# A change to a kernel

A Trainium2 kernel in raw Bass. Each change is traced through the code before it is run; then its result is given, and at the end why.

## The inputs

From the reference program:

~~~python
kernel_name = 'mk_flamingo_gated_d4_seqx_r4_9e7516'
~~~

The reference program's inputs, by name, type and shape:

~~~text
x: float32 [8, 112, 1024]
ctx_4096: float32 [8, 375, 1024]
g_xattn: float32 [4]
g_ffn: float32 [4]
L0_xattn_Wq: float32 [1536, 1024]
L0_xattn_Wk: float32 [384, 1024]
L0_xattn_Wv: float32 [384, 1024]
L0_xattn_Wo: float32 [1024, 1536]
L0_ffn_qweight: int8 [1024, 1024]
L0_ffn_wparams: float32 [1024]
L0_ffn_bias: float32 [1024]
L1_xattn_Wq: float32 [1024, 1024]
L1_xattn_bq: float32 [1024]
L1_xattn_Wk: float32 [1024, 1024]
L1_xattn_bk: float32 [1024]
L1_ffn_Wq: float32 [64, 1024]
L1_ffn_Wr: float32 [48, 64]
L1_ffn_aux_keys: float32 [256, 64]
L1_ffn_aux_values: float32 [256, 1024]
L1_ffn_Wvd: float32 [64, 1024]
L1_ffn_Wvu: float32 [1024, 64]
L1_ffn_Wu1: float32 [256, 1024]
L1_ffn_bu1: float32 [256]
L1_ffn_Wu2: float32 [1, 256]
L1_ffn_bu2: float32 [1]
L1_ffn_gate_w1: float32 []
L1_ffn_gate_bias: float32 []
L1_ffn_log_rel: float32 [256]
L2_xattn_Wq: float32 [1024, 1024]
L2_xattn_Wk: float32 [1024, 256]
L2_xattn_Wv: float32 [1024, 256]
L2_xattn_Wo: float32 [1024, 1024]
L2_ffn_w_gate_up: float32 [8192, 1024]
L2_ffn_w_down: float32 [1024, 4096]
L3_xattn_affine_w: float32 [16]
L3_xattn_affine_b: float32 [1]
L3_ffn_gate_w: float32 [8, 1024]
L3_ffn_lora_A: float32 [8, 64, 1024]
L3_ffn_lora_B: float32 [8, 1024, 64]
~~~

## The kernel

This version passes the check below. Parts that the changes do not touch are left out, as marked.

~~~python
from contextlib import ExitStack
import concourse.bass as bass
from concourse import mybir
F32 = mybir.dt.float32
BF16 = mybir.dt.bfloat16
FP8 = mybir.dt.float8e4
I8 = mybir.dt.int8
U32 = mybir.dt.uint32
ALU = mybir.AluOpType
ACT = mybir.ActivationFunctionType
AX = mybir.AxisListType.X
B, Q, D = 8, 112, 1024
CTX = 375
P = 128
KC = D // P
PAIRS = B // 2
CT = 125
CTILES = CTX // CT
# ... lines 19 to 24 left out
        self.full = [ctx.enter_context(nc.semaphore(f"bank_full{k}")) for k in range(8)]
        self.free = [ctx.enter_context(nc.semaphore(f"bank_free{k}")) for k in range(8)]
# ... lines 27 to 36 left out
    def tile(self, name):
        return self.banks.tile[self.at[name][0]]
    def full(self, name):
        return self.banks.full[self.at[name][0]]
    def free(self, name):
        return self.banks.free[self.at[name][0]]
    def count(self, name, turn):
        k, n = self.at[name]
        return turn * self.per[k] + (self.start[k] + n + 1)
class Scope:
# ... lines 47 to 50 left out
    def sb(self, name, shape, dt=F32):
        return self.ctx.enter_context(self.nc.sbuf_tensor(f"{self.stage}_{name}", shape, dt))
    def sem(self, name):
        self.sems.append(self.nc.alloc_semaphore(f"{self.stage}_{name}"))
        return self.sems[-1]
# ... lines 56 to 67 left out
def fold(w):
    return w.rearrange("(k p) n -> p k n", p=P)
# ... lines 70 to 73 left out
        block = ctx.enter_context(nc.Block())
        @block.sync
        def _(sp):
            sp.dma_start(C.ident[:], masks["ident"]).then_inc(loaded, 16)
            sp.dma_start(C.gates[:, 0:4], rows(g_xattn, P)).then_inc(loaded, 16)
            sp.dma_start(C.gates[:, 4:8], rows(g_ffn, P)).then_inc(loaded, 16)
        @block.scalar
        def _(act):
            act.wait_ge(loaded, 48)
            act.activation(C.gates[:], C.gates[:], ACT.Tanh)
        @block.vector
        def _(dve):
            dve.wait_ge(loaded, 48)
            dve.tensor_copy(C.identb[:], C.ident[:])
        @block.tensor
        def _(pe):
            for k in range(8):
                pe.sem_inc(banks.free[k], 1)
def stream_x(sp, x, x_in, x_out, x_loaded, x_done, x_stored):
    for s in range(2):
        sp.dma_start(x[:, s, :], x_in[s]).then_inc(x_loaded[s], 16)
    def store(b, p, s):
        sp.wait_ge(x_done, b + 1)
        sp.dma_start(x_out[b], x[:, s, :]).then_inc(x_stored[s], 16)
        sp.wait_ge(x_stored[s], p * 16 + 16)
    with sp.Fori(0, PAIRS - 1) as p:
        for s in range(2):
            store(p * 2 + s, p, s)
            sp.dma_start(x[:, s, :], x_in[p * 2 + (s + 2)]).then_inc(x_loaded[s], 16)
    for s in range(2):
        store(B - 2 + s, PAIRS - 1, s)
# ... lines 105 to 139 left out
        s_ = Scope(nc, ctx, "qffn")
# ... lines 141 to 143 left out
        bi = s_.sb("bias", [Q, D])
# ... lines 145 to 155 left out
        x_loaded = [s_.sem(f"x_loaded{i}") for i in range(2)]
        x_stored = [s_.sem(f"x_stored{i}") for i in range(2)]
        q_ready, qT_ready, y_ready, x_done = s_.sem("q_ready"), s_.sem("qT_ready"), s_.sem("y_ready"), s_.sem("x_done")
        part_done = s_.sem("part_done")
        rows_scaled = s_.sem("rows_scaled")
        turns = Turns(banks, [(("T", s), s) for s in range(2)]
                      + [(("y", s, n), 2 + 2 * s + n) for s in range(2) for n in range(2)], PAIRS)
        block = ctx.enter_context(nc.Block())
        @block.sync
        def _(sp):
            sp.dma_start(w8[:].bitcast(U32), fold(qweightT)).then_inc(w_loaded, 16)
            sp.dma_start(wp[:], rows(wparams, Q)).then_inc(rows_loaded, 16)
            sp.dma_start(bi[:], rows(bias, Q)).then_inc(rows_loaded, 16)
            stream_x(sp, x, x_in, x_out, x_loaded, x_done, x_stored)
# ... lines 170 to 233 left out
        def _(pool):
            pool.wait_ge(rows_loaded, 32)
            gp = C.gates[0:Q, gate:gate + 1]
            for v in (wp, bi):
                pool.tensor_scalar(v[:], v[:], gp, 1.0, ALU.mult, ALU.mult).then_inc(rows_scaled, 1)
            pool.wait_ge(rows_scaled, 2)
            with pool.Fori(0, PAIRS) as p:
                for s in range(2):
                    pool.wait_ge(y_ready, p * 2 + (s + 1))
                    pool.tensor_tensor(y[:, s, :], y[:, s, :], wp[:], ALU.mult)
                    pool.tensor_tensor(x[:, s, :], x[:, s, :], bi[:], ALU.add).then_inc(part_done, 1)
                    pool.wait_ge(part_done, p * 2 + (s + 1))
                    pool.tensor_tensor(x[:, s, :], x[:, s, :], y[:, s, :], ALU.add).then_inc(x_done, 1)
def turn_rows(pe, C, turns, src, name, s, p, n=2):
    for h in range(n):
        t = (name, s, h)
        pe.wait_ge(turns.free(t), turns.count(t, p))
        for k in range(4):
            c = (4 * h + k) * P
            mm = pe.transpose(turns.tile(t)[:, k * Q:(k + 1) * Q], src[:, c:c + P], C.ident[0:Q, 0:Q])
        mm.then_inc(turns.full(t), 1)
def copy_turned(act, turns, dst, name, s, p, ready, n=2):
    for h in range(n):
        t = (name, s, h)
        act.wait_ge(turns.full(t), turns.count(t, p))
        act.activation(dst[:, 4 * h:4 * h + 4, :], turns.tile(t)[:, 0:4 * Q].rearrange("p (k q) -> p k q", k=4),
                       ACT.Copy).then_inc(turns.free(t), 1)
    act.drain().then_inc(ready, 1)
def project(pe, turns, lhsT, w, name, s, p, n=2):
# ... lines 263 to 269 left out
def plain_attention(nc, C, banks, gate, x_in, x_out, A):
    SCALE = float(D) ** -0.5
    with ExitStack() as ctx:
        s_ = Scope(nc, ctx, "plain")
        wq, wk = s_.sb("wq", [P, KC, D]), s_.sb("wk", [P, KC, D])
# ... lines 275 to 278 left out
        cT, cN = s_.sb("ctxT", [P, 2, KC, CTX]), s_.sb("ctx", [CT, 2, CTILES, D])
        pr, pT = s_.sb("probs", [Q, 2, CTX]), s_.sb("probsT", [CT, 2, CTILES, Q])
        nmax, rsum, coef = (s_.sb(n, [Q, 2, 1]) for n in ("nmax", "rsum", "coef"))
        qbk, total = s_.sb("qbk", [Q, 2, 1]), s_.sb("total", [Q, 2, 1])
        norm = Norm(s_, 2)
        wq_loaded, wk_loaded, b_loaded = s_.sem("wq_loaded"), s_.sem("wk_loaded"), s_.sem("b_loaded")
        x_loaded = [s_.sem(f"x_loaded{i}") for i in range(2)]
        x_stored = [s_.sem(f"x_stored{i}") for i in range(2)]
        ctx_loaded = [s_.sem(f"ctx_loaded{i}") for i in range(2)]
        ctx_free = [s_.sem(f"ctx_free{i}") for i in range(2)]
        z_ready, zT_ready, q_ready, qT_ready, t_ready, tT_ready = (
            s_.sem(n) for n in ("z_ready", "zT_ready", "q_ready", "qT_ready", "t_ready", "tT_ready"))
        max_ready, probs_ready, pT_ready, x_done = (
            s_.sem(n) for n in ("max_ready", "probs_ready", "pT_ready", "x_done"))
        order = []
# ... lines 294 to 296 left out
        turns = Turns(banks, order, PAIRS)
        block = ctx.enter_context(nc.Block())
        @block.sync
        def _(sp):
            sp.dma_start(wq[:], fold(A["L1_xattn_WqT"])).then_inc(wq_loaded, 16)
            sp.dma_start(wk[:], fold(A["L1_xattn_Wk"])).then_inc(wk_loaded, 16)
            stream_x(sp, x, x_in, x_out, x_loaded, x_done, x_stored)
        @block.gpsimd
        def _(pool):
            pool.dma_start(bq[:], rows(A["L1_xattn_bq"], Q)).then_inc(b_loaded, 16)
            pool.dma_start(bk[:], A["L1_xattn_bk"]).then_inc(b_loaded, 16)
            with pool.Fori(0, PAIRS) as p:
                for s in range(2):
                    pool.wait_ge(ctx_free[s], p + 1)
                    pool.dma_start(cT[:, s], A["ctxT"][p * 2 + s].rearrange("(k p) n -> p k n", p=P)).then_inc(ctx_loaded[s], 16)
                    pool.dma_start(cN[:, s], A["ctx_4096"][p * 2 + s].rearrange("(t p) n -> p t n", p=CT)).then_inc(ctx_loaded[s], 16)
# ... lines 313 to 361 left out
        def _(act):
            with act.Fori(0, PAIRS) as p:
# ... lines 364 to 371 left out
                for s in range(2):
                    t = ("S", s, 0)
                    act.wait_ge(max_ready, p * 2 + (s + 1))
                    act.activation(pr[:, s, :], turns.tile(t)[0:Q, 0:CTX], ACT.Exp, bias=nmax[:, s, :], scale=SCALE,
                                   accum_out=rsum[:, s, :])
# ... lines 377 to 430 left out
def memory_ffn(nc, C, banks, gate, x_in, x_out, A):
    BOT, RDIM, NSLOT, HU = 64, 48, 256, 256
    TAU_LOW, TAU_HIGH, EARLY_EXIT = 0.5, 2.0, 0.05
    with ExitStack() as ctx:
        s_ = Scope(nc, ctx, "mem")
# ... lines 436 to 449 left out
        nmax, rsum, coef, var_z, log_var, learned, unsure, keep = (
            s_.sb(n, [Q, 2]) for n in ("nmax", "rsum", "coef", "var_z", "log_var", "learned", "unsure", "keep"))
# ... lines 452 to 456 left out
        x_loaded = [s_.sem(f"x_loaded{i}") for i in range(2)]
        x_stored = [s_.sem(f"x_stored{i}") for i in range(2)]
# ... lines 459 to 461 left out
        max_ready, w_ready, wT_ready, v_ready, x_done = (
            s_.sem(n) for n in ("max_ready", "w_ready", "wT_ready", "v_ready", "x_done"))
        prep = Turns(banks, [("lsum", 0), ("rk", 1), ("av", 2)], 1)
        turns = Turns(banks, [(("zT", s, h), 2 * s + h) for s in range(2) for h in range(2)]
                      + [("query", 4), ("hid", 5), ("rq", 6), ("learned", 7)]
                      + [(("scores", s), s) for s in range(2)] + [(("wT", s), 2 + s) for s in range(2)] + [("v", 4)]
                      + [(("o", s, h), (5, 6, 7, 0)[2 * s + h]) for s in range(2) for h in range(2)], PAIRS)
# ... lines 469 to 473 left out
        block = ctx.enter_context(nc.Block())
        @block.sync
        def _(sp):
            with sp.Fori(0, PAIRS) as p:
                for s in range(2):
                    sp.wait_ge(pre_free[s], p + 1)
                    sp.dma_start(x[:, s, :], x_in[p * 2 + s]).then_inc(pre_loaded[s], 16)
            for s in range(2):
                sp.wait_ge(pre_free[s], PAIRS + 1)
            stream_x(sp, x, x_in, x_out, x_loaded, x_done, x_stored)
        @block.gpsimd
        def _(pool):
            for dst, src in weights:
                pool.dma_start(dst[:], src).then_inc(w_loaded, 16)
# ... lines 488 to 554 left out
        def _(act):
# ... lines 556 to 564 left out
            with act.Fori(0, PAIRS) as p:
# ... lines 566 to 573 left out
                for c in range(2):
                    act.activation(hidT[:, c, :], turns.tile("hid")[:, c * 2 * Q:(c + 1) * 2 * Q], ACT.Gelu_apprx_tanh,
                                   bias=bu1[:, c:c + 1])
# ... lines 577 to 686 left out
def experts_ffn(nc, C, banks, gate, x_in, x_out, A):
    NE, RANK = 8, 64
    R = NE * RANK
    with ExitStack() as ctx:
        s_ = Scope(nc, ctx, "moe")
# ... lines 692 to 697 left out
        nmax, both = s_.sb("nmax", [Q, 2]), s_.sb("both", [Q, 2])
# ... lines 699 to 701 left out
        x_loaded = [s_.sem(f"x_loaded{i}") for i in range(2)]
        x_stored = [s_.sem(f"x_stored{i}") for i in range(2)]
        z_ready, zT_ready, max_ready, prob_ready, h_ready, hT_ready, x_done, numbered = (
            s_.sem(n) for n in ("z_ready", "zT_ready", "max_ready", "prob_ready", "h_ready", "hT_ready", "x_done", "numbered"))
        turns = Turns(banks, [(("zT", s, i), 4 * s + i) for s in range(2) for i in range(2)]
                      + [((n, s), 4 * s + i) for n, i in (("gate", 2), ("h", 3)) for s in range(2)]
                      + [(("hT", s, 0), 4 * s) for s in range(2)]
                      + [(("o", s, i), 4 * s + 1 + i) for s in range(2) for i in range(2)], PAIRS)
        weights = [(aT, fold(A["L3_lora_AT"])), (bT, fold(A["L3_lora_BT"])), (gT, fold(A["L3_ffn_gate_wT"]))]
        block = ctx.enter_context(nc.Block())
        @block.sync
        def _(sp):
            stream_x(sp, x, x_in, x_out, x_loaded, x_done, x_stored)
        @block.gpsimd
        def _(pool):
            pool.iota(number[:], pattern=[[1, NE]], base=0, channel_multiplier=0,
                      allow_small_or_imprecise_dtypes=True).then_inc(numbered, 1)
            for dst, src in weights:
                pool.dma_start(dst[:], src).then_inc(w_loaded, 16)
# ... lines 721 to 742 left out
        def _(act):
            with act.Fori(0, PAIRS) as p:
                for s in range(2):
                    norm.root(act, s, p * 2 + s)
                for s in range(2):
                    copy_turned(act, turns, zT[:, s], "zT", s, p, zT_ready)
                for s in range(2):
                    t = ("gate", s)
                    act.wait_ge(max_ready, p * 2 + (s + 1))
                    act.activation(prob[:, s, :], turns.tile(t)[0:Q, 0:NE], ACT.Exp, bias=nmax[:, s:s + 1]).then_inc(turns.free(t), 1)
                    act.drain().then_inc(prob_ready, 1)
                for s in range(2):
                    copy_turned(act, turns, hT[:, s], "hT", s, p, hT_ready, n=1)
# ... lines 756 to 805 left out
def latent_attention(nc, C, banks, gate, x_in, x_out, A, nearest):
    H, KV, HD = 16, 4, 96
    G = H // KV
    S = CTX + Q
    DK, DQ = KV * HD, H * HD
    OC = DQ // P
    SCALE = float(HD) ** -0.5
    KT = [(k * CT, CT) for k in range(CTILES)] + [(CTX, Q)]
    with ExitStack() as ctx:
        s_ = Scope(nc, ctx, "latent")
        wk, wv = s_.sb("wk", [P, KC, DK]), s_.sb("wv", [P, KC, DK])
        wq, wo = s_.sb("wq", [P, KC, DQ]), s_.sb("wo", [P, OC, D])
        x, z = s_.sb("x", [Q, 2, D]), s_.sb("z", [Q, D])
        hT = s_.sb("hT", [P, KC, S])
        kT, v = s_.sb("kT", [HD, KV, S]), s_.sb("v", [P, 4, DK])
        q, qT = s_.sb("q", [Q, DQ]), s_.sb("qT", [HD, H, Q])
        pr, pT = s_.sb("probs", [Q, 2, S]), s_.sb("probsT", [P, 2, 4, Q])
        o, oT = q, s_.sb("oT", [P, OC, Q])
        y = z
        nmax, rsum = s_.sb("nmax", [Q, H]), s_.sb("rsum", [Q, H])
# ... lines 826 to 829 left out
        wk_loaded, wv_loaded, wq_loaded, wo_loaded = (s_.sem(n) for n in ("wk_loaded", "wv_loaded", "wq_loaded", "wo_loaded"))
        x_loaded = [s_.sem(f"x_loaded{i}") for i in range(2)]
        x_stored = [s_.sem(f"x_stored{i}") for i in range(2)]
        hT_free, ctx_loaded, xy_free, xy_loaded = (s_.sem(n) for n in ("hT_free", "ctx_loaded", "xy_free", "xy_loaded"))
# ... lines 834 to 837 left out
        max_ready, probs_ready, pT_ready, heads_done, o_ready, oT_ready, y_ready, x_done = (
            s_.sem(n) for n in ("max_ready", "probs_ready", "pT_ready", "heads_done", "o_ready", "oT_ready", "y_ready", "x_done"))
        groups = ([("v", i) for i in range(CTILES)] + [("zT", 0, i) for i in range(2)] + [("v", 3)]
                  + [("k", i) for i in range(KV)] + [("q", i) for i in range(3)] + [("qT", i) for i in range(4)])
        order = [(g, i % 4) for i, g in enumerate(groups)]
# ... lines 843 to 850 left out
        turns = Turns(banks, order, B)
        block = ctx.enter_context(nc.Block())
        @block.sync
        def _(sp):
            def load_x(b, s):
                sp.dma_start(x[:, s, :], x_in[b]).then_inc(x_loaded[s], 16)
            def load_rest(b):
                sp.wait_ge(hT_free, b + 1)
                sp.dma_start(hT[:, :, 0:CTX], A["ctxT"][b].rearrange("(k p) n -> p k n", p=P)).then_inc(ctx_loaded, 16)
# ... lines 860 to 863 left out
            with sp.Fori(0, PAIRS) as p:
                for s in range(2):
                    sp.wait_ge(x_stored[s], p * 16 + 16)
                    load_x(p * 2 + s, s)
                    load_rest(p * 2 + s)
            for s in range(2):
                sp.wait_ge(x_stored[s], 16 * PAIRS + 16)
            sp.wait_ge(rank_stored, 16 * B + 16)
        @block.gpsimd
        def _(pool):
            for s in range(2):
                pool.sem_inc(x_stored[s], 16)
            pool.sem_inc(rank_stored, 16)
            pool.dma_start(wv[:], fold(A["L0_xattn_WvT"])).then_inc(wv_loaded, 16)
            pool.dma_start(wk[:], fold(A["L0_xattn_WkT"])).then_inc(wk_loaded, 16)
            pool.dma_start(wq[:], fold(A["L0_xattn_WqT"])).then_inc(wq_loaded, 16)
            pool.dma_start(wo[:], fold(A["L0_xattn_WoT"])).then_inc(wo_loaded, 16)
            with pool.Fori(0, PAIRS) as p:
                for s in range(2):
                    pool.wait_ge(y_ready, p * 2 + (s + 1))
                    pool.tensor_tensor(x[:, s, :], x[:, s, :], y[:], ALU.add).then_inc(x_done, 1)
        @block.tensor
        def _(pe):
# ... lines 887 to 892 left out
            def sequence(b):
                pe.wait_ge(ctx_loaded, b * 16 + 16)
# ... lines 895 to 903 left out
                pe.wait_ge(wq_loaded, 16)
                for i in range(3):
                    fill(("q", i), b, lambda k: hT[:, k, CTX:S], lambda k: wq[:, k, i * 512:(i + 1) * 512], Q, 512, KC)
                for i in range(4):
                    t = ("qT", i)
                    pe.wait_ge(q_ready, b * 3 + min(3, (i * 4 * HD + 4 * HD - 1) // 512 + 1))
# ... lines 910 to 916 left out
                for step in range(H + 3):
# ... lines 918 to 925 left out
                    if 0 <= h < H:
                        t = ("pT", h)
                        pe.wait_ge(probs_ready, b * H + (h + 1))
# ... lines 929 to 933 left out
                    if h >= 0:
                        t = ("o", h // G)
                        pe.wait_ge(pT_ready, b * H + (h + 1))
# ... lines 937 to 941 left out
                        mm.then_inc(turns.full(t) if h % G == G - 1 else heads_done, 1)
                for i in range(3):
                    t = ("oT", i)
                    pe.wait_ge(o_ready, b * KV + min(KV, (i * 512 + 511) // (G * HD) + 1))
# ... lines 946 to 950 left out
                pe.wait_ge(oT_ready, b + 1)
                pe.wait_ge(wo_loaded, 16)
# ... lines 953 to 956 left out
        def squares(act, t):
            act.activation(near[:], xy[:, 0, :], ACT.Square, bias=here[:, 0, t:t + 1])
            act.activation(far[:], xy[:, 1, :], ACT.Square, bias=here[:, 1, t:t + 1]).then_inc(sq_ready, 1)
        @block.scalar
        def _(act):
            with act.Fori(0, PAIRS) as p:
                for s in range(2):
# ... lines 964 to 972 left out
                    def empty(t, dst, src, scale=1.0):
                        act.wait_ge(turns.full(t), turns.count(t, b))
                        act.activation(dst, src, ACT.Copy, scale=scale).then_inc(turns.free(t), 1)
                    norm.root(act, 0, b)
                    for i in range(CTILES):
                        empty(("v", i), v[0:CT, i, :], turns.tile(("v", i))[0:CT, 0:DK])
                        if i < 2:
                            distances()
                    copy_turned(act, turns, hT[:, :, CTX:S], "zT", 0, b, zT_ready)
                    empty(("v", 3), v[0:Q, 3, :], turns.tile(("v", 3))[0:Q, 0:DK])
                    act.drain().then_inc(v_ready, 1)
                    for i in range(KV):
                        empty(("k", i), kT[:, i, :], turns.tile(("k", i))[0:HD, 0:S])
                        distances()
                    act.drain().then_inc(kT_ready, 1)
                    for i in range(3):
                        empty(("q", i), q[:, i * 512:(i + 1) * 512], turns.tile(("q", i))[0:Q, :], scale=SCALE)
# ... lines 990 to 992 left out
                    act.sem_inc(hT_free, 1)
                    for i in range(4):
                        empty(("qT", i), qT[:, 4 * i:4 * i + 4, :],
                              turns.tile(("qT", i))[0:HD, 0:4 * Q].rearrange("p (j q) -> p j q", j=4))
                        act.drain().then_inc(qT_ready, 1)
                    for h in range(H):
                        t = ("S", h)
                        act.wait_ge(max_ready, b * H + (h + 1))
                        if h >= 2:
                            act.wait_ge(turns.full(("pT", h - 2)), turns.count(("pT", h - 2), b))
                        act.activation(pr[:, h % 2, :], turns.tile(t)[0:Q, 0:S], ACT.Exp, bias=nmax[:, h:h + 1],
                                       accum_out=rsum[:, h:h + 1]).then_inc(turns.free(t), 1)
                        act.drain().then_inc(probs_ready, 1)
# ... lines 1006 to 1008 left out
                    for i in range(3):
                        empty(("oT", i), oT[:, 4 * i:4 * i + 4, :],
                              turns.tile(("oT", i))[:, 0:4 * Q].rearrange("p (j q) -> p j q", j=4))
                    act.drain().then_inc(oT_ready, 1)
                    for i in range(2):
                        empty(("y", i), y[:, i * 512:(i + 1) * 512], turns.tile(("y", i))[0:Q, :],
                              scale=C.gates[0:Q, gate:gate + 1])
                    act.drain().then_inc(y_ready, 1)
                    act.wait_ge(x_done, b + 1)
                    act.dma_start(x_out[b], x[:, s, :]).then_inc(x_stored[s], 16)
        @block.vector
        def _(dve):
            dve.sem_inc(hT_free, 1)
            dve.sem_inc(xy_free, 1)
            dve.sem_inc(sq_free, 1)
            with dve.Fori(0, PAIRS) as p:
                for s in range(2):
                    b = p * 2 + s
                    dve.wait_ge(x_loaded[s], p * 16 + 16)
# ... lines 1028 to 1045 left out
                    dve.sem_inc(xy_free, 1)
                    dve.sem_inc(rank_ready, 1)
                    for step in range(H + 3):
                        h = step
                        if h < H:
                            t = ("S", h)
                            dve.wait_ge(turns.full(t), turns.count(t, b))
                            dve.tensor_reduce(nmax[:, h:h + 1], turns.tile(t)[0:Q, 0:S], AX, ALU.max, negate=True)\
                               .then_inc(max_ready, 1)
                        h = step - 2
                        if 0 <= h < H:
                            t = ("pT", h)
                            dve.wait_ge(turns.full(t), turns.count(t, b))
                            if h >= 2:
# ... lines 1060 to 1062 left out
                                else:
                                    dve.wait_ge(heads_done, b * (H - KV) + (g - g // G + 1))
                            dve.tensor_copy(pT[0:CT, h % 2, 0:3, :], turns.tile(t)[0:CT, 0:3 * Q].rearrange("p (k q) -> p k q", k=3))
                            dve.tensor_copy(pT[0:Q, h % 2, 3, :], turns.tile(t)[0:Q, 3 * Q:4 * Q]).then_inc(turns.free(t), 1)
                            dve.drain().then_inc(pT_ready, 1)
                        h = step - 3
                        if h >= 0 and h % G == G - 1:
                            g = h // G
                            t = ("o", g)
                            dve.reciprocal(rsum[:, g * G:(g + 1) * G], rsum[:, g * G:(g + 1) * G])
                            dve.drain()
                            dve.wait_ge(turns.full(t), turns.count(t, b))
                            dve.tensor_tensor(o[:, g * G * HD:(g + 1) * G * HD].rearrange("q (h d) -> q h d", h=G),
                                              turns.tile(t)[0:Q, 0:G * HD].rearrange("q (h d) -> q h d", h=G),
                                              rsum[:, g * G:(g + 1) * G].unsqueeze(2).broadcast_to([Q, G, HD]), ALU.mult)\
                               .then_inc(turns.free(t), 1)
                            dve.drain().then_inc(o_ready, 1)
def grouped_attention(nc, C, banks, gate, x_in, x_out, A):
    HD, QUADS = 32, 8
    DKV = 256
    SCALE = float(HD) ** -0.5
    with ExitStack() as ctx:
        s_ = Scope(nc, ctx, "grouped")
        wq, wo = s_.sb("wq", [P, KC, D]), s_.sb("wo", [P, KC, D])
        wk, wv = s_.sb("wk", [P, KC, DKV]), s_.sb("wv", [P, KC, DKV])
# ... lines 1088 to 1095 stand in the diff
        x_loaded = [s_.sem(f"x_loaded{i}") for i in range(2)]
        x_stored = [s_.sem(f"x_stored{i}") for i in range(2)]
        ctx_loaded = [s_.sem(f"ctx_loaded{i}") for i in range(2)]
# ... lines 1099 to 1134 stand in the diff
            def fill(t, b, lhsT, rhs, m, n, chunks):
                pe.wait_ge(turns.free(t), turns.count(t, b))
                for k in range(chunks):
                    mm = pe.matmul(turns.tile(t)[0:m, 0:n], lhsT(k), rhs(k), start=(k == 0), stop=(k == chunks - 1))
                mm.then_inc(turns.full(t), 1)
            with pe.Fori(0, PAIRS) as p:
                for s in range(2):
                    b = p * 2 + s
                    pe.wait_ge(ctx_loaded[s], p * 16 + 16)
                    for i in range(2):
                        fill(("k", i), b, lambda k: wk[:, k, i * P:(i + 1) * P], lambda k: cT[:, s, k, :], P, CTX, KC)
                    for i in range(CTILES):
                        fill(("v", i), b, lambda k: cT[:, s, k, i * CT:(i + 1) * CT], lambda k: wv[:, k, :], CT, DKV, KC)
                    pe.wait_ge(z_ready, b + 1)
                    turn_rows(pe, C, turns, z, "zT", 0, b)
                    pe.wait_ge(zT_ready, b + 1)
                    pe.wait_ge(wq_loaded, 16)
                    project(pe, turns, zT, wq, "q", 0, b)
                    pe.wait_ge(q_ready, b + 1)
# ... lines 1154 to 1160 stand in the diff
                                t = ("S", m, j)
                                r = slice(j * HD, (j + 1) * HD)
# ... lines 1163 to 1192 stand in the diff
        def _(act):
            with act.Fori(0, PAIRS) as p:
                for s in range(2):
                    b = p * 2 + s
                    def empty(t, dst, src, scale=1.0):
                        act.wait_ge(turns.full(t), turns.count(t, b))
                        act.activation(dst, src, ACT.Copy, scale=scale).then_inc(turns.free(t), 1)
                    norm.root(act, 0, b)
                    for i in range(2):
                        empty(("k", i), kT[:, i, :], turns.tile(("k", i))[:, 0:CTX])
                    for i in range(CTILES):
                        empty(("v", i), v[:, i, :], turns.tile(("v", i))[0:CT, 0:DKV])
                    act.drain().then_inc(kv_ready, 1)
                    act.sem_inc(ctx_free[s], 1)
                    copy_turned(act, turns, zT, "zT", 0, b, zT_ready)
                    for i in range(2):
                        empty(("q", 0, i), q[:, i * 512:(i + 1) * 512], turns.tile(("q", 0, i))[0:Q, :], scale=SCALE)
                    act.drain().then_inc(q_ready, 1)
                    copy_turned(act, turns, qT, "qT", 0, b, qT_ready)
                    def last_tile(m):
                        t = ("pT", m, 2)
                        act.wait_ge(turns.full(t), turns.count(t, b))
                        if m >= 2:
                            if m == 5:
                                act.wait_ge(turns.full(("o", 0)), turns.count(("o", 0), b))
                            else:
# ... lines 1219 to 1239 stand in the diff
                for s in range(2):
                    b = p * 2 + s
# ... lines 1242 to 1248 stand in the diff
                                t = ("S", m, j)
# ... lines 1250 to 1256 stand in the diff
                                    dve.wait_ge(turns.full(("o", 0)), turns.count(("o", 0), b))
                                else:
                                    dve.wait_ge(heads_done, b * 6 + (m - 1 - (m > 5)))
                            for k in range(2):
                                t = ("pT", m, k)
# ... lines 1262 to 1279 stand in the diff
                        dve.wait_ge(turns.full(t), turns.count(t, b))
                        dve.scalar_tensor_tensor(out=x[:, s, c], in0=turns.tile(t)[0:Q, :], scalar=C.gates[0:Q, gate:gate + 1],
                                                 in1=x[:, s, c], op0=ALU.mult, op1=ALU.add).then_inc(turns.free(t), 1)
                    dve.drain().then_inc(x_done, 1)
def quantise_weights(nc, C, banks, wall, scales, codes):
    with ExitStack() as ctx:
        s_ = Scope(nc, ctx, "weights")
        W = 4096
        raw, q, code = s_.sb("raw", [P, 2, W]), s_.sb("q", [P, 2, W], BF16), s_.sb("code", [P, 2, W], FP8)
        scale, rscale = s_.sb("scale", [P, 2, 4]), s_.sb("rscale", [P, 2, 4])
        raw_loaded = [s_.sem(f"raw_loaded{i}") for i in range(2)]
        code_stored = [s_.sem(f"code_stored{i}") for i in range(2)]
        raw_free, q_ready, code_ready = s_.sem("raw_free"), s_.sem("q_ready"), s_.sem("code_ready")
        passed = s_.sem("passed")
        NGU, NU = 16, wall.shape[0]
        turns = Turns(banks, [((s, i), 4 * s + i) for s in range(2) for i in range(4)], NU // 2)
        block = ctx.enter_context(nc.Block())
        @block.sync
        def _(sp):
            with sp.Fori(0, NU // 2) as p:
                for s in range(2):
                    sp.wait_ge(raw_free, p * 2 + (s + 1))
                    sp.dma_start(raw[:, s, :], wall[p * 2 + s]).then_inc(raw_loaded[s], 16)
        @block.vector
        def _(dve):
            dve.sem_inc(raw_free, 2)
            def units(first, last, n):
                with dve.Fori(first // 2, last // 2) as p:
                    for s in range(2):
# ... lines 1309 to 1316 left out
                        dve.reciprocal(rscale[:, s, 0:n], scale[:, s, 0:n])
# ... lines 1318 to 1328 left out
        def _(pe):
            def units(first, last, n):
                with pe.Fori(first // 2, last // 2) as p:
                    for s in range(2):
                        pe.wait_ge(q_ready, p * 2 + (s + 1))
                        for i in range(4):
                            t = (s, i)
                            pe.wait_ge(turns.free(t), turns.count(t, p))
                            o = turns.tile(t)[:].bitcast(BF16)
                            for j in range(8):
                                m = 8 * i + j
                                c = (m % 4 * 8 + m // 4) * P if n == 4 else m * P
                                mm = pe.transpose(o[:, j * P:(j + 1) * P], q[:, s, c:c + P], C.identb[:])
                            mm.then_inc(turns.full(t), 1)
            units(0, NGU, 4)
            units(NGU, NU, 1)
        @block.scalar
        def _(act):
            for s in range(2):
                act.sem_inc(code_stored[s], 32)
            with act.Fori(0, NU // 2) as p:
                for s in range(2):
                    act.wait_ge(code_stored[s], p * 32 + 32)
                    for i in range(4):
                        t = (s, i)
                        act.wait_ge(turns.full(t), turns.count(t, p))
                        act.sem_inc(passed, 1)
# ... lines 1356 to 1363 left out
def hadamard_ffn(nc, C, banks, gate, x_in, x_out, A, scales, codes):
# ... lines 1365 to 1367 left out
    with ExitStack() as ctx:
        s_ = Scope(nc, ctx, "ffn")
# ... lines 1370 to 1386 left out
        passed = s_.sem("passed")
        x_loaded = [s_.sem(f"x_loaded{i}") for i in range(2)]
        x_stored = [s_.sem(f"x_stored{i}") for i in range(2)]
        q_ready, qT_ready, gs_ready, sl_ready, us_ready, h_ready = (
            s_.sem(n) for n in ("q_ready", "qT_ready", "gs_ready", "sl_ready", "us_ready", "h_ready"))
        sum_ready, diff_ready, hq_ready, hqT_ready, x_done = (
            s_.sem(n) for n in ("sum_ready", "diff_ready", "hq_ready", "hqT_ready", "x_done"))
        prep = Turns(banks, [(("sd", i), i) for i in range(2)], 1)
        order = [(("xT", s), 4 + s) for s in range(2)] + [("sx", 6)]
        for j in range(16):
            order += [(("g", j), 2 * (j % 2)), (("u", j), 2 * (j % 2) + 1)]
        for s in range(2):
            order += [(("h", s, i), 4 + i % 4) for i in range(8)]
            order += [(("hT", s, i), i) for i in range(4)] + [(("y", s, i), 2 * s + i) for i in range(2)]
        turns = Turns(banks, order, PAIRS)
        block = ctx.enter_context(nc.Block())
        @block.sync
        def _(sp):
            sp.dma_start(had[:], A["hadamard"]).then_inc(w_loaded, 16)
            sp.dma_start(sgu[:], scales[0:16].rearrange("u p r -> p u r")).then_inc(w_loaded, 16)
            sp.dma_start(sd[:], scales[16:24].rearrange("u p r -> p u r")).then_inc(w_loaded, 16)
            for i in range(4):
                sp.dma_start(wgu[:, 4 * i:4 * i + 4, :].bitcast(U32), codes[4 * i:4 * i + 4].rearrange("u p w -> p u w"))\
                  .then_inc(w_loaded, 16)
            sp.dma_start(wd[:].bitcast(U32), codes[16:24].rearrange("u p w -> p u w")).then_inc(w_loaded, 16)
            stream_x(sp, x, x_in, x_out, x_loaded, x_done, x_stored)
        @block.tensor
        def _(pe):
# ... lines 1415 to 1422 left out
            with pe.Fori(0, PAIRS) as p:
# ... lines 1424 to 1437 left out
                for j in range(16):
                    for name, u0 in (("g", 0), ("u", 8)):
                        t = (name, j)
                        pe.wait_ge(turns.free(t), turns.count(t, p))
                        pe.sem_inc(passed, 1)
# ... lines 1443 to 1458 left out
                for s in range(2):
# ... lines 1460 to 1468 left out
                    for i in range(2):
                        t = ("y", s, i)
                        pe.wait_ge(turns.free(t), turns.count(t, p))
                        pe.sem_inc(passed, 1)
# ... lines 1473 to 1514 left out
        def _(pool):
            with pool.Fori(0, PAIRS) as p:
                for j in range(16):
                    pool.wait_ge(sl_ready, p * 16 + (j + 1))
                    pool.wait_ge(us_ready, p * 16 + (j + 1))
                    pool.tensor_tensor(h[:, 2 * j:2 * j + 2, :], sl[:, j % 2], us[:, j % 2], ALU.mult).then_inc(h_ready, 1)
                for s in range(2):
                    for k in range(1, 5):
                        src, dst = (ha, hb) if k % 2 else (hb, ha)
                        (a, b), (_, d) = half(src[:], k), half(dst[:], k)
                        pool.wait_ge(sum_ready, (p * 2 + s) * 4 + k)
                        for l in range(1 << k):
                            op = pool.tensor_tensor(d[:, :, l, 0:SPLIT], a[:, :, l, 0:SPLIT], b[:, :, l, 0:SPLIT], ALU.subtract)
                        op.then_inc(diff_ready, 1)
# ... lines 1529 to 1612 left out
def gather_points(nc, C, banks, gate, x_in, x_out, A, nearest):
    K, R, AR = 16, Q // 16, KC * Q // 16
    U = 2 * K
    with ExitStack() as ctx:
        s_ = Scope(nc, ctx, "points")
# ... lines 1618 to 1620 left out
        bias, count, eights = s_.sb("bias", [P, 1]), s_.sb("count", [P, 1]), s_.sb("eights", [P, KC])
# ... lines 1622 to 1634 left out
        passed = s_.sem("passed")
        x_loaded = [s_.sem(f"x_loaded{i}") for i in range(2)]
        x_stored = [s_.sem(f"x_stored{i}") for i in range(2)]
# ... lines 1638 to 1640 left out
        spread_ready, onehot_ready, val_ready, flat_ready, x_done = (
# ... lines 1642 to 1655 left out
        order = []
# ... lines 1657 to 1665 left out
        turns = Turns(banks, order, PAIRS)
        block = ctx.enter_context(nc.Block())
# ... lines 1668 to 1693 left out
        def _(pool):
            with pool.Fori(0, PAIRS) as p:
                for s in range(2):
                    pool.wait_ge(idx_used, p * 2 + (s + 1))
                    pool.dma_start(idx[:, s], nearest[p * 2 + s]).then_inc(idx_loaded[s], 16)
# ... lines 1699 to 1851 left out
def layout(a):
# ... lines 1853 to 1865 left out
    order = [16 * (m // 4) + 4 * j + m % 4 for m in range(8) for j in range(4)]
# ... lines 1867 to 1884 left out
def program(nc, A, x_in, x_out, only=None):
    with ExitStack() as ctx:
        banks = Banks(nc, ctx)
        C = Consts(nc, ctx)
# ... lines 1889 to 1920 left out
    A = {n: nc.dram_tensor(n, v.shape, mybir.dt.from_np(v.dtype), kind="ExternalInput").ap() for n, v in arrays.items()}
# ... lines 1922 to 1924 left out
~~~

## The check

Each version is built for the chip and then run in the instruction-level simulator with its race detector on. The run must end, and the outputs must be finite and agree with the reference within bounds. A version can fail by a data race, a semaphore race, a deadlock, NaN or inf, wrong values, a read of memory that it has not written, or a refusal by the build. The simulator fills memory that was never written with NaN and refuses most reads of bytes that still belong to an earlier tile.

## Change 1, to the kernel above

~~~diff
--- before.py
+++ after.py
@@ -1088,8 +1088,8 @@
         x, z, q = s_.sb("x", [Q, 2, D]), s_.sb("z", [Q, D]), s_.sb("q", [Q, D])
         zT, qT, oT = (s_.sb(n, [P, KC, Q]) for n in ("zT", "qT", "oT"))
         cT = s_.sb("ctxT", [P, 2, KC, CTX])
-        kT, v, o = s_.sb("kT", [P, 2, CTX]), s_.sb("v", [CT, CTILES, DKV]), s_.sb("o", [Q, D])
-        pr, pT = s_.sb("probs", [Q, 2, 4, CTX]), s_.sb("probsT", [CT, 2, CTILES, 4, Q])
+        kT, v = s_.sb("kT", [P, 2, CTX]), s_.sb("v", [CT, CTILES, DKV])
+        pr, pT = s_.sb("probs", [Q, 3, 4, CTX]), s_.sb("probsT", [CT, 2, CTILES, 4, Q])
         nmax, rsum = s_.sb("nmax", [Q, QUADS, 4]), s_.sb("rsum", [Q, QUADS, 4])
         norm = Norm(s_, 1)
         wkv_loaded, wq_loaded, wo_loaded = s_.sem("wkv_loaded"), s_.sem("wq_loaded"), s_.sem("wo_loaded")
@@ -1099,36 +1099,45 @@
         ctx_free = [s_.sem(f"ctx_free{i}") for i in range(2)]
         z_ready, zT_ready, kv_ready, q_ready, qT_ready = (
             s_.sem(n) for n in ("z_ready", "zT_ready", "kv_ready", "q_ready", "qT_ready"))
-        max_ready, probs_ready, pT_ready, heads_done, o_ready, oT_ready, x_done = (
-            s_.sem(n) for n in ("max_ready", "probs_ready", "pT_ready", "heads_done", "o_ready", "oT_ready", "x_done"))
+        last_ready = s_.sem("last_ready")
+        passed = s_.sem("passed")
+        max_ready, exp_ready, sum_ready, probs_ready, pT_ready, heads_done, oT_ready, x_done = (
+            s_.sem(n) for n in ("max_ready", "exp_ready", "sum_ready", "probs_ready", "pT_ready", "heads_done", "oT_ready", "x_done"))
         order = [(("k", i), i) for i in range(2)] + [(("v", i), 2 + i) for i in range(CTILES)]
         order += [(("zT", 0, i), 5 + i) for i in range(2)] + [(("q", 0, i), i) for i in range(2)]
         order += [(("qT", 0, i), 2 + i) for i in range(2)]
-        for m in range(QUADS + 1):
+        for m in range(QUADS + 3):
             if m < QUADS:
                 order += [(("S", m, j), j) for j in range(4)]
-            if m >= 1:
-                order += [(("pT", m - 1, k), 4 + k) for k in range(CTILES)]
-                if (m - 1) % 4 == 0:
-                    order.append((("o", (m - 1) // 4), 7))
-        order += [(("oT", 0, i), 4 + i) for i in range(2)] + [(("y", 0, i), 6 + i) for i in range(2)]
+            if 2 <= m < QUADS + 2:
+                order += [(("pT", m - 2, k), 4 + k) for k in range(CTILES)]
+            if m >= 3 and (m - 3) % 4 == 0:
+                order.append((("o", (m - 3) // 4), 7))
+        order += [(("y", 0, i), 6 - i) for i in range(2)]
         turns = Turns(banks, order, B)
         block = ctx.enter_context(nc.Block())
         @block.sync
         def _(sp):
-            stream_x(sp, x, x_in, x_out, x_loaded, x_done, x_stored)
-        @block.gpsimd
-        def _(pool):
-            pool.dma_start(wk[:], fold(A["L2_xattn_Wk"])).then_inc(wkv_loaded, 16)
-            pool.dma_start(wv[:], fold(A["L2_xattn_Wv"])).then_inc(wkv_loaded, 16)
+            sp.dma_start(wk[:], fold(A["L2_xattn_Wk"])).then_inc(wkv_loaded, 16)
+            sp.dma_start(cT[:, 0], A["ctxT"][0].rearrange("(k p) n -> p k n", p=P)).then_inc(ctx_loaded[0], 16)
+            sp.dma_start(wv[:], fold(A["L2_xattn_Wv"])).then_inc(wkv_loaded, 16)
             for s in range(2):
-                pool.dma_start(cT[:, s], A["ctxT"][s].rearrange("(k p) n -> p k n", p=P)).then_inc(ctx_loaded[s], 16)
-            pool.dma_start(wq[:], fold(A["L2_xattn_Wq"])).then_inc(wq_loaded, 16)
-            pool.dma_start(wo[:], fold(A["L2_xattn_Wo"])).then_inc(wo_loaded, 16)
-            with pool.Fori(1, PAIRS) as p:
-                for s in range(2):
-                    pool.wait_ge(ctx_free[s], p)
-                    pool.dma_start(cT[:, s], A["ctxT"][p * 2 + s].rearrange("(k p) n -> p k n", p=P)).then_inc(ctx_loaded[s], 16)
+                sp.dma_start(x[:, s, :], x_in[s]).then_inc(x_loaded[s], 16)
+            sp.dma_start(wq[:], fold(A["L2_xattn_Wq"])).then_inc(wq_loaded, 16)
+            sp.dma_start(cT[:, 1], A["ctxT"][1].rearrange("(k p) n -> p k n", p=P)).then_inc(ctx_loaded[1], 16)
+            sp.dma_start(wo[:], fold(A["L2_xattn_Wo"])).then_inc(wo_loaded, 16)
+            def store(b, p, s):
+                sp.wait_ge(x_done, b + 1)
+                sp.dma_start(x_out[b], x[:, s, :]).then_inc(x_stored[s], 16)
+                sp.wait_ge(x_stored[s], p * 16 + 16)
+            with sp.Fori(0, PAIRS - 1) as p:
+                for s in range(2):
+                    sp.wait_ge(ctx_free[s], p + 1)
+                    sp.dma_start(cT[:, s], A["ctxT"][p * 2 + (s + 2)].rearrange("(k p) n -> p k n", p=P)).then_inc(ctx_loaded[s], 16)
+                    store(p * 2 + s, p, s)
+                    sp.dma_start(x[:, s, :], x_in[p * 2 + (s + 2)]).then_inc(x_loaded[s], 16)
+            for s in range(2):
+                store(B - 2 + s, PAIRS - 1, s)
         @block.tensor
         def _(pe):
             pe.wait_ge(wkv_loaded, 32)
@@ -1154,7 +1163,7 @@
                     turn_rows(pe, C, turns, q, "qT", 0, b)
                     pe.wait_ge(kv_ready, b + 1)
                     pe.wait_ge(qT_ready, b + 1)
-                    for step in range(QUADS + 1):
+                    for step in range(QUADS + 3):
                         m = step
                         if m < QUADS:
                             for j in range(4):
@@ -1163,30 +1172,31 @@
                                 pe.wait_ge(turns.free(t), turns.count(t, b))
                                 pe.matmul(turns.tile(t)[0:Q, 0:CTX], qT[r, m, :], kT[r, m // 4, :], start=True, stop=True)\
                                   .then_inc(turns.full(t), 1)
-                        m = step - 1
-                        if m >= 0:
+                        m = step - 2
+                        if 0 <= m < QUADS:
                             pe.wait_ge(probs_ready, (b * QUADS + (m + 1)) * 4)
                             for k in range(CTILES):
                                 t = ("pT", m, k)
                                 pe.wait_ge(turns.free(t), turns.count(t, b))
                                 for j in range(4):
-                                    mm = pe.transpose(turns.tile(t)[0:CT, j * Q:(j + 1) * Q], pr[:, m % 2, j, k * CT:(k + 1) * CT],
+                                    mm = pe.transpose(turns.tile(t)[0:CT, j * Q:(j + 1) * Q], pr[:, m % 3, j, k * CT:(k + 1) * CT],
                                                       C.ident[0:Q, 0:Q])
                                 mm.then_inc(turns.full(t), 1)
+                        m = step - 3
+                        if m >= 0:
                             t = ("o", m // 4)
-                            pe.wait_ge(pT_ready, (b * QUADS + (m + 1)) * 3)
+                            pe.wait_ge(pT_ready, b * QUADS + (m + 1))
+                            pe.wait_ge(last_ready, b * QUADS + (m + 1))
                             if m % 4 == 0:
                                 pe.wait_ge(turns.free(t), turns.count(t, b))
-                            for j in range(4):
-                                g = 4 * (m // 4) + j
-                                c = (m % 4) * P + j * HD
-                                for k in range(CTILES):
-                                    mm = pe.matmul(turns.tile(t)[0:Q, c:c + HD], pT[:, m % 2, k, j, :], v[:, k, g * HD:(g + 1) * HD],
+                            for k in range(CTILES):
+                                for j in range(4):
+                                    g = 4 * (m // 4) + j
+                                    mm = pe.matmul(turns.tile(t)[j * HD:(j + 1) * HD, (m % 4) * Q:(m % 4 + 1) * Q],
+                                                   v[:, k, g * HD:(g + 1) * HD], pT[:, m % 2, k, j, :],
                                                    start=(k == 0), stop=(k == CTILES - 1))
                             mm.then_inc(turns.full(t) if m % 4 == 3 else heads_done, 1)
-                    pe.wait_ge(o_ready, b * 2 + 2)
-                    turn_rows(pe, C, turns, o, "oT", 0, b)
-                    pe.wait_ge(oT_ready, b + 1)
+                    pe.wait_ge(oT_ready, b * 2 + 2)
                     pe.wait_ge(wo_loaded, 16)
                     project(pe, turns, oT, wo, "y", 0, b)
         @block.scalar
@@ -1219,21 +1229,36 @@
                                 act.wait_ge(heads_done, b * 6 + (m - 1 - (m > 5)))
                         act.activation(pT[:, m % 2, 2, :, :], turns.tile(t)[0:CT, 0:4 * Q].rearrange("p (j q) -> p j q", j=4),
                                        ACT.Copy).then_inc(turns.free(t), 1)
-                        act.drain().then_inc(pT_ready, 1)
-                    for m in range(QUADS):
-                        for j in range(4):
-                            t = ("S", m, j)
-                            act.wait_ge(max_ready, (b * QUADS + m) * 4 + (j + 1))
-                            if m >= 2 and j == 0:
-                                u = ("pT", m - 2, 2)
-                                act.wait_ge(turns.full(u), turns.count(u, b))
-                            act.activation(pr[:, m % 2, j, :], turns.tile(t)[0:Q, 0:CTX], ACT.Exp, bias=nmax[:, m, j:j + 1],
-                                           accum_out=rsum[:, m, j:j + 1]).then_inc(turns.free(t), 1)
-                            act.drain().then_inc(probs_ready, 1)
-                        if m >= 1:
-                            last_tile(m - 1)
-                    last_tile(QUADS - 1)
-                    copy_turned(act, turns, oT, "oT", 0, b, oT_ready)
+                        act.drain().then_inc(last_ready, 1)
+                    def outputs(g):
+                        empty(("o", g), oT[:, 4 * g:4 * g + 4, :],
+                              turns.tile(("o", g))[:, 0:4 * Q].rearrange("p (m q) -> p m q", m=4))
+                        act.drain().then_inc(oT_ready, 1)
+                    for m in range(QUADS + 2):
+                        if m < QUADS:
+                            for j in range(4):
+                                t = ("S", m, j)
+                                act.wait_ge(max_ready, (b * QUADS + m) * 4 + (j + 1))
+                                if m >= 3 and j == 0:
+                                    u = ("pT", m - 3, 2)
+                                    act.wait_ge(turns.full(u), turns.count(u, b))
+                                act.activation(pr[:, m % 3, j, :], turns.tile(t)[0:Q, 0:CTX], ACT.Exp, bias=nmax[:, m, j:j + 1],
+                                               accum_out=rsum[:, m, j:j + 1]).then_inc(turns.free(t), 1)
+                            act.drain().then_inc(exp_ready, 1)
+                        if m >= 2:
+                            last_tile(m - 2)
+                        if m == 7:
+                            outputs(0)
+                    outputs(1)
+        @block.gpsimd
+        def _(pool):
+            with pool.Fori(0, B) as b:
+                for m in range(QUADS):
+                    pool.wait_ge(sum_ready, b * QUADS + (m + 1))
+                    pool.sem_inc(passed, 1)
+                    for j in range(4):
+                        pool.tensor_scalar(pr[:, m % 3, j, :], pr[:, m % 3, j, :], rsum[:, m, j:j + 1], 1.0, ALU.mult, ALU.mult)\
+                            .then_inc(probs_ready, 1)
         @block.vector
         def _(dve):
             with dve.Fori(0, PAIRS) as p:
@@ -1242,7 +1267,7 @@
                     dve.wait_ge(x_loaded[s], p * 16 + 16)
                     norm.statistics(dve, x[:, s, :], 0)
                     norm.scale(dve, x[:, s, :], z[:], 0, b).then_inc(z_ready, 1)
-                    for step in range(QUADS + 1):
+                    for step in range(QUADS + 2):
                         m = step
                         if m < QUADS:
                             for j in range(4):
@@ -1250,7 +1275,9 @@
                                 dve.wait_ge(turns.full(t), turns.count(t, b))
                                 dve.tensor_reduce(nmax[:, m, j:j + 1], turns.tile(t)[0:Q, 0:CTX], AX, ALU.max, negate=True)\
                                    .then_inc(max_ready, 1)
-                        m = step - 1
+                            dve.wait_ge(exp_ready, b * QUADS + (m + 1))
+                            dve.reciprocal(rsum[:, m, :], rsum[:, m, :]).then_inc(sum_ready, 1)
+                        m = step - 2
                         if m >= 0:
                             if m >= 2:
                                 if m == 5:
@@ -1262,18 +1289,7 @@
                                 dve.wait_ge(turns.full(t), turns.count(t, b))
                                 dve.tensor_copy(pT[:, m % 2, k, :, :], turns.tile(t)[0:CT, 0:4 * Q].rearrange("p (j q) -> p j q", j=4))\
                                    .then_inc(turns.free(t), 1)
-                                dve.drain().then_inc(pT_ready, 1)
-                            if m % 4 == 3:
-                                g = m // 4
-                                t = ("o", g)
-                                dve.reciprocal(rsum[:, 4 * g:4 * g + 4, :], rsum[:, 4 * g:4 * g + 4, :])
-                                dve.drain()
-                                dve.wait_ge(turns.full(t), turns.count(t, b))
-                                dve.tensor_tensor(o[:, g * 512:(g + 1) * 512].rearrange("q (h d) -> q h d", h=16),
-                                                  turns.tile(t)[0:Q, :].rearrange("q (h d) -> q h d", h=16),
-                                                  rsum[:, 4 * g:4 * g + 4, :].rearrange("q m j -> q (m j)").unsqueeze(2)
-                                                  .broadcast_to([Q, 16, HD]), ALU.mult).then_inc(turns.free(t), 1)
-                                dve.drain().then_inc(o_ready, 1)
+                            dve.drain().then_inc(pT_ready, 1)
                     for i in range(2):
                         t = ("y", 0, i)
                         c = slice(i * 512, (i + 1) * 512)
~~~

### Trace

**Step 1. The diff by hunk.**
- Buffers: `o` is gone, `pr` goes from 2 to 3 slots, and `oT` stays.
- Semaphores: `o_ready` is dropped. `last_ready`, `passed`, `exp_ready` and `sum_ready` are new.
- `order`: pT moves to step m+2 and o to m+3 (bank 7). The `oT` turns vanish, and y uses banks 6 and 5.
- SP takes over all loads (wk, wv, wq, wo, cT, x) and its own store loop. The old pool DMA block goes.
- PE: 11 steps. Transposes read `m % 3`. The o product is turned: output `[j*HD:(j+1)*HD, (m%4)*Q...]`, v stationary, pT moving, k outer, j inner.
- ACT: Exp per m with one drain, `last_tile(m - 2)`, and `outputs(g)` copying bank 7 into `oT`.
- Pool: scales `pr` in place by the reciprocal sums.
- DVE: reciprocal per m, pT lag 2, one drain per m, and no division at the end.

**Step 2. Space.** Growth is 6000 - 4096 = 1904 bytes per partition. The listed large tensors give 65536 + 16384 + 16384 + 10752 + 24000 + 6072 + 18000 + 10752 = 167880, against about 208 KiB usable. There is ample room.

**Step 3. Loads on SP.** PE needs `wkv_loaded` 32, and two DMAs of 16 give exactly that, so both have landed. `ctx_loaded[s]` is 16 for the first pair. For p = 0, SP waits `ctx_free[s]` at 1, and ACT raises it after evacuating k and v of b = s, when PE has finished reading `cT[:, s]`. It then loads batch s+2, so `ctx_loaded[s]` becomes 32, which PE wants at p = 1. For p = 2 the wait is 3 and the batches are 6 and 7; Fori ends there (PAIRS - 1 = 3). The final stores are batches 6 and 7 with p = 3, waiting 64. Does `cT` waiting before the store block anything? `ctx_free` for b precedes `x_done` for b, so no.

**Step 4. Bank sequences.** Bank 7 holds only o0 and o1. Bank 6: zT1, eight pT k=2, y0. Bank 5: zT0, eight pT k=1, y1. Bank 4: v2, eight pT k=0. PE issues each bank's turns in that order. Evacuators: pT k=0,1 by DVE, k=2 by ACT, y by DVE, o by ACT through `empty`, which increments `turns.free`. Every turn has one full and one free.

**Step 5. The probability chain.** ACT does four Exp, then `act.drain().then_inc(exp_ready, 1)`. DVE waits `b * QUADS + (m + 1)`, inverts `rsum[:, m, :]` and increments `sum_ready` on completion. Pool waits the same count and scales four slices, and `probs_ready` gains 4 per m. PE waits `(b * QUADS + (m + 1)) * 4`: 4 at first, 32 at the end of b = 0, 64 at the end of b = 1. Each semaphore has one producer. Pool operands are SBUF with a `[Q,1]` fp32 scalar, the form `qffn` uses. `passed` has no waiter.

**Step 6. Reuse of `pr` and `rsum`.** Is slot m%3 overwritten too early? At m = 3, ACT waits the full of `("pT", 0, 2)`, the last transpose of quad 0. PE waited for Pool first, and the Trainium skill's TensorE page says matmuls complete in program order, so both Pool's and PE's accesses are past. Across batches, `last_tile(7)` waits pT(7,2), which covers all slots and Pool's last `rsum` reads. DVE's `nmax` rewrite comes after `exp_ready`.

**Step 7. Reuse of `pT`.** Slot m%2 needs o(m-2) done. `heads_done` rises for m = 0,1,2,4,5,6. The waits are m=2 → 1, m=3 → 2, m=4 → 3, m=5 → full of o0 (raised at m=3), m=6 → 4 (o4), m=7 → 5 (o5). All match. In the next batch, ACT has passed the full of o1, and DVE has passed the fulls of y, which follow it on PE. The o product waits for `pT_ready` (DVE, one per m) and `last_ready` (ACT, one per m), at b*8+m+1.

**Step 8. Deadlock at a middle trip, step 7.** PE runs S(7), which needs Exp(6). It then runs pT(5), which needs Pool(5), DVE's copies of pT(4) in its step 6, and ACT's `last_tile(4)` in iteration 6. Then o(4) waits for bank 7's free from `outputs(0)`. ACT reaches that after Exp(7) (max from DVE step 7, pT(4,2) from PE step 6) and `last_tile(5)` (pT(5,2), issued before o(4); full of o0 from step 6). No cycle forms. DVE step 7 stalls on Exp(7), which needs nothing from DVE beyond the maxima already given.

**Step 9. First and last trips.** At m = 0, DVE's `exp_ready` wait follows its four maxima, and S(0) uses banks freed by q and qT. At the end, PE step 9 does pT(7) and o(6), and step 10 does o(7). ACT iterations 8 and 9 do `last_tile(6)` and `(7)`, then `outputs(1)` waits o1. DVE steps 8 and 9 copy pT(6) and pT(7). `oT_ready` reaches b*2+2. y0 in bank 6 needs `last_tile(7)`, done before `outputs(1)`; y1 in bank 5 needs DVE step 9.

**Step 10. The turned product.** v slice [125, 32] and pT [125, 112] give [32, 112], at partitions 32j and columns up to 448 of 512. Four groups are open at once in bank 7: does the start at j = 1 clear j = 0? The skill's PSUM page gives the zero region as the bank times the quadrants written, and groups in different quadrants are independent. Each j is its own quadrant. The start for m+1 clears only bits, and m's columns are already closed. Column tiles with outputs at 32j are the TensorE page's recipe; the row span is the same for all four, so the different-row-tile conflict does not arise.

**Step 11. Values.** Old feature index: g*512 + (m%4)*128 + j*32 + d, that is m*128 + j*32 + d. `oT[j*32+d, m, q]` is the same under `fold(wo)`. The kv head 4*(m//4)+j is unchanged. Scaling row q by 1/rsum[q, m, j] before the product equals dividing after. ACT reads all 128 partitions and 448 columns, all written.

**Step 12. Removed pieces and `oT` reuse.** `o_ready` and its wait go together, and no printed line still names `o`. `oT` is rewritten in b+1 only after S fulls that follow PE's projection of b.

**Step 13. Weighing.** No fault was found. The riskiest access is the four interleaved accumulations in bank 7, closed by the output slice `[j * HD:(j + 1) * HD, ...]`, which keeps each in its own quadrant. Residual doubt is the builder's treatment of fp32 column tiles at partition 96. The forecast is a pass.

Verdict before the run: it passes the check (chance of passing: 82 in 100).

### Result

The version passed the check.

## Why change 1 passed

A near version failed with a semaphore race:

~~~text
SemaphoreRace: Activation (I-4849) increments semaphore 138:grouped_pT_ready from 20 to 21 and is not ordered after PE (I-3896)'s wait for it >= 18, which can be met by DVE (I-5487) (incremented it to 18) and also by this update: on hardware the wait may pass after either.
~~~

From that version to this one:

~~~diff
--- before.py
+++ after.py
@@ -1100,4 +1100,6 @@
         z_ready, zT_ready, kv_ready, q_ready, qT_ready = (
             s_.sem(n) for n in ("z_ready", "zT_ready", "kv_ready", "q_ready", "qT_ready"))
+        last_ready = s_.sem("last_ready")
+        passed = s_.sem("passed")
         max_ready, exp_ready, sum_ready, probs_ready, pT_ready, heads_done, oT_ready, x_done = (
             s_.sem(n) for n in ("max_ready", "exp_ready", "sum_ready", "probs_ready", "pT_ready", "heads_done", "oT_ready", "x_done"))
@@ -1184,5 +1186,6 @@
                         if m >= 0:
                             t = ("o", m // 4)
-                            pe.wait_ge(pT_ready, (b * QUADS + (m + 1)) * 3)
+                            pe.wait_ge(pT_ready, b * QUADS + (m + 1))
+                            pe.wait_ge(last_ready, b * QUADS + (m + 1))
                             if m % 4 == 0:
                                 pe.wait_ge(turns.free(t), turns.count(t, b))
@@ -1227,5 +1230,5 @@
                         act.activation(pT[:, m % 2, 2, :, :], turns.tile(t)[0:CT, 0:4 * Q].rearrange("p (j q) -> p j q", j=4),
                                        ACT.Copy).then_inc(turns.free(t), 1)
-                        act.drain().then_inc(pT_ready, 1)
+                        act.drain().then_inc(last_ready, 1)
                     def outputs(g):
                         empty(("o", g), oT[:, 4 * g:4 * g + 4, :],
@@ -1253,4 +1256,5 @@
                 for m in range(QUADS):
                     pool.wait_ge(sum_ready, b * QUADS + (m + 1))
+                    pool.sem_inc(passed, 1)
                     for j in range(4):
                         pool.tensor_scalar(pr[:, m % 3, j, :], pr[:, m % 3, j, :], rsum[:, m, j:j + 1], 1.0, ALU.mult, ALU.mult)\
@@ -1286,5 +1290,5 @@
                                 dve.tensor_copy(pT[:, m % 2, k, :, :], turns.tile(t)[0:CT, 0:4 * Q].rearrange("p (j q) -> p j q", j=4))\
                                    .then_inc(turns.free(t), 1)
-                                dve.drain().then_inc(pT_ready, 1)
+                            dve.drain().then_inc(pT_ready, 1)
                     for i in range(2):
                         t = ("y", 0, i)
~~~

The easiest place to break was the wait in front of the turned product. PE now issues the transposes of quad m+1 before it waits for the copies of quad m (`m = step - 2` precedes `m = step - 3`).

The near version kept one count: `pT_ready` rose twice per quad on DVE and once on ACT, and PE waited `(b * QUADS + (m + 1)) * 3`. At b = 0, m = 5 that is 18. Quad 6's transposes are already issued, so its copies may raise the count before that wait is passed. ACT's one for quad 6 also reaches 18 from 17, without DVE's second for quad 5, behind its copy of `pT[:, m % 2, 1, :, :]`. The message names ACT's 20 to 21, likely quad 6's copy, as unordered after the wait for 18.

In this version `act.drain().then_inc(last_ready, 1)` and a single `dve.drain().then_inc(pT_ready, 1)` per quad give each semaphore one producer, so 6 means that engine's sixth quad. The rule, where every increment adds 1 as here, is that an increment which a wait does not count must be ordered after that wait or after the increments that it counts.

The earlier kernel also shared the count, but PE waited for quad m before transposing quad m+1.

The trace in hindsight. Step 7 decided it: it records `pT_ready` as "(DVE, one per m)" and `last_ready` as "(ACT, one per m)", each awaited at b*8+m+1. It does not ask what a shared count would do now that the transposes run ahead, which is the risk the near version shows.

The recount agrees: 167880 bytes, final stores waiting 64, `heads_done` waits 1, 2, 3, 4 and 5 for quads 2, 3, 4, 6 and 7.

The residual doubt of Step 13, fp32 column tiles at partition 96, is settled for the build and the simulator; a run on a chip is not run.

To carry over. When a software pipeline is deepened so that a producer issues the next group before waiting for the last, check each counting semaphore that two engines increment: one engine's increments for the next group can stand in for the other's missing ones.
